# New order of the GRU steps across the four batch lanes, and new placement of the logits units carried beside them

A Trainium2 kernel in raw Bass, reviewed for correctness before it was run.

## The reference

~~~python
import numpy as np
import jax
import jax.numpy as jnp
def _softmax(x, axis=-1):
    return jax.nn.softmax(x, axis=axis)
def _gelu(x):
    return jax.nn.gelu(x, approximate=True)
def _silu(x):
    return jax.nn.silu(x)
def _sigmoid(x):
    return jax.nn.sigmoid(x)
def _layernorm(x, axis=-1, eps=1e-05):
    m = jnp.mean(x, axis=axis, keepdims=True)
    v = jnp.var(x, axis=axis, keepdims=True)
    return (x - m) / jnp.sqrt(v + eps)
def _scatter_add(tgt, idx, src, axis=0):
    return tgt.at[idx].add(src)
def _segment_sum(src, seg, n):
    return jax.ops.segment_sum(src, seg, n)
kernel_name = 'mk_rec_standalone_d1_rec_r8_c4306e'
def setup_inputs(seed: int=0):
    np.random.seed(seed)
    _w = jnp.asarray
    def _rec_inputs():
        import jax
        import jax.numpy as jnp
        _rk = jax.random.key(seed)
        r_input_ids = jnp.stack([jax.random.randint(jax.random.fold_in(jax.random.fold_in(_rk, 1), 0), (2048,), 106, 99921, jnp.int32), jax.random.randint(jax.random.fold_in(jax.random.fold_in(_rk, 1), 1), (2048,), 89, 99959, jnp.int32), jax.random.randint(jax.random.fold_in(jax.random.fold_in(_rk, 1), 2), (2048,), 2, 99940, jnp.int32), jax.random.randint(jax.random.fold_in(jax.random.fold_in(_rk, 1), 3), (2048,), 316, 99943, jnp.int32), jax.random.randint(jax.random.fold_in(jax.random.fold_in(_rk, 1), 4), (2048,), 169, 99593, jnp.int32), jax.random.randint(jax.random.fold_in(jax.random.fold_in(_rk, 1), 5), (2048,), 329, 99969, jnp.int32), jax.random.randint(jax.random.fold_in(jax.random.fold_in(_rk, 1), 6), (2048,), 114, 12496, jnp.int32), jax.random.randint(jax.random.fold_in(jax.random.fold_in(_rk, 1), 7), (2048,), 50, 99981, jnp.int32), jax.random.randint(jax.random.fold_in(jax.random.fold_in(_rk, 1), 8), (2048,), 92, 99987, jnp.int32), jax.random.randint(jax.random.fold_in(jax.random.fold_in(_rk, 1), 9), (2048,), 300, 99932, jnp.int32), jax.random.randint(jax.random.fold_in(jax.random.fold_in(_rk, 1), 10), (2048,), 24, 99983, jnp.int32), jax.random.randint(jax.random.fold_in(jax.random.fold_in(_rk, 1), 11), (2048,), 217, 99967, jnp.int32), jax.random.randint(jax.random.fold_in(jax.random.fold_in(_rk, 1), 12), (2048,), 96, 99965, jnp.int32), jax.random.randint(jax.random.fold_in(jax.random.fold_in(_rk, 1), 13), (2048,), 27, 99951, jnp.int32), jax.random.randint(jax.random.fold_in(jax.random.fold_in(_rk, 1), 14), (2048,), 333, 99890, jnp.int32), jax.random.randint(jax.random.fold_in(jax.random.fold_in(_rk, 1), 15), (2048,), 233, 99819, jnp.int32), jax.random.randint(jax.random.fold_in(jax.random.fold_in(_rk, 1), 16), (2048,), 104, 99995, jnp.int32), jax.random.randint(jax.random.fold_in(jax.random.fold_in(_rk, 1), 17), (2048,), 49, 99405, jnp.int32), jax.random.randint(jax.random.fold_in(jax.random.fold_in(_rk, 1), 18), (2048,), 173, 99990, jnp.int32), jax.random.randint(jax.random.fold_in(jax.random.fold_in(_rk, 1), 19), (2048,), 68, 99908, jnp.int32), jax.random.randint(jax.random.fold_in(jax.random.fold_in(_rk, 1), 20), (2048,), 58, 12490, jnp.int32), jax.random.randint(jax.random.fold_in(jax.random.fold_in(_rk, 1), 21), (2048,), 25, 99874, jnp.int32), jax.random.randint(jax.random.fold_in(jax.random.fold_in(_rk, 1), 22), (2048,), 14, 99866, jnp.int32), jax.random.randint(jax.random.fold_in(jax.random.fold_in(_rk, 1), 23), (2048,), 97, 99829, jnp.int32), jax.random.randint(jax.random.fold_in(jax.random.fold_in(_rk, 1), 24), (2048,), 185, 99903, jnp.int32), jax.random.randint(jax.random.fold_in(jax.random.fold_in(_rk, 1), 25), (2048,), 142, 99974, jnp.int32), jax.random.randint(jax.random.fold_in(jax.random.fold_in(_rk, 1), 26), (2048,), 64, 99770, jnp.int32), jax.random.randint(jax.random.fold_in(jax.random.fold_in(_rk, 1), 27), (2048,), 32, 99905, jnp.int32), jax.random.randint(jax.random.fold_in(jax.random.fold_in(_rk, 1), 28), (2048,), 89, 12462, jnp.int32), jax.random.randint(jax.random.fold_in(jax.random.fold_in(_rk, 1), 29), (2048,), 35, 99994, jnp.int32), jax.random.randint(jax.random.fold_in(jax.random.fold_in(_rk, 1), 30), (2048,), 203, 99911, jnp.int32), jax.random.randint(jax.random.fold_in(jax.random.fold_in(_rk, 1), 31), (2048,), 3, 99940, jnp.int32), jax.random.randint(jax.random.fold_in(jax.random.fold_in(_rk, 1), 32), (2048,), 15, 99969, jnp.int32), jax.random.randint(jax.random.fold_in(jax.random.fold_in(_rk, 1), 33), (2048,), 565, 99947, jnp.int32), jax.random.randint(jax.random.fold_in(jax.random.fold_in(_rk, 1), 34), (2048,), 221, 99937, jnp.int32), jax.random.randint(jax.random.fold_in(jax.random.fold_in(_rk, 1), 35), (2048,), 48, 99687, jnp.int32), jax.random.randint(jax.random.fold_in(jax.random.fold_in(_rk, 1), 36), (2048,), 85, 99979, jnp.int32), jax.random.randint(jax.random.fold_in(jax.random.fold_in(_rk, 1), 37), (2048,), 12, 12454, jnp.int32), jax.random.randint(jax.random.fold_in(jax.random.fold_in(_rk, 1), 38), (2048,), 37, 12499, jnp.int32), jax.random.randint(jax.random.fold_in(jax.random.fold_in(_rk, 1), 39), (2048,), 113, 99917, jnp.int32), jax.random.randint(jax.random.fold_in(jax.random.fold_in(_rk, 1), 40), (2048,), 6, 12492, jnp.int32), jax.random.randint(jax.random.fold_in(jax.random.fold_in(_rk, 1), 41), (2048,), 81, 99796, jnp.int32), jax.random.randint(jax.random.fold_in(jax.random.fold_in(_rk, 1), 42), (2048,), 37, 99799, jnp.int32), jax.random.randint(jax.random.fold_in(jax.random.fold_in(_rk, 1), 43), (2048,), 18, 99979, jnp.int32), jax.random.randint(jax.random.fold_in(jax.random.fold_in(_rk, 1), 44), (2048,), 146, 99921, jnp.int32), jax.random.randint(jax.random.fold_in(jax.random.fold_in(_rk, 1), 45), (2048,), 19, 12498, jnp.int32), jax.random.randint(jax.random.fold_in(jax.random.fold_in(_rk, 1), 46), (2048,), 67, 99859, jnp.int32), jax.random.randint(jax.random.fold_in(jax.random.fold_in(_rk, 1), 47), (2048,), 88, 12486, jnp.int32), jax.random.randint(jax.random.fold_in(jax.random.fold_in(_rk, 1), 48), (2048,), 199, 99913, jnp.int32), jax.random.randint(jax.random.fold_in(jax.random.fold_in(_rk, 1), 49), (2048,), 60, 99900, jnp.int32)], axis=1)
        r_input_mask = jax.random.randint(jax.random.fold_in(_rk, 2), (2048, 50), 1, 2, jnp.int32)
        return (r_input_ids, r_input_mask)
    r_input_ids, r_input_mask = _rec_inputs()
    def _L0_rec_setup():
        import jax, jax.numpy as jnp
        import numpy as np
        V = 12500
        H = 128
        B = 1024
        T = 50
        def _gru_scan(x, kernel, rec_kernel, bias):
            b_i, b_r = (bias[0], bias[1])
            xp = jnp.einsum('bth,hk->btk', x, kernel) + b_i
            def step(h, xt):
                rec = h @ rec_kernel + b_r
                xz, xr, xh = jnp.split(xt, 3, axis=-1)
                rz, rr, rh = jnp.split(rec, 3, axis=-1)
                z = jax.nn.sigmoid(xz + rz)
                r = jax.nn.sigmoid(xr + rr)
                hh = jnp.tanh(xh + r * rh)
                h_new = z * h + (1.0 - z) * hh
                return (h_new, h_new)
            h0 = jnp.zeros((x.shape[0], rec_kernel.shape[0]), dtype=x.dtype)
            _, hs = jax.lax.scan(step, h0, jnp.swapaxes(xp, 0, 1))
            return jnp.swapaxes(hs, 0, 1)
        key = jax.random.key(seed)
        k1, k2, k3, k4 = jax.random.split(key, 4)
        input_ids = jax.random.randint(k1, (B, T), 0, V + 1, dtype=jnp.int64)
        input_mask = jnp.ones((B, T), dtype=jnp.int64)
        emb_table = jax.random.normal(k2, (V + 1, H), dtype=jnp.float32) * 0.05
        gru_kernel = jax.random.normal(k3, (H, 3 * H), dtype=jnp.float32) * 0.05
        gru_rec_kernel = jax.random.normal(k4, (H, 3 * H), dtype=jnp.float32) * 0.05
        gru_bias = jnp.zeros((2, 3 * H), dtype=jnp.float32)
        return {'input_ids': input_ids, 'input_mask': input_mask, 'emb_table': emb_table, 'gru_kernel': gru_kernel, 'gru_rec_kernel': gru_rec_kernel, 'gru_bias': gru_bias}
    _L0_rec_all = _L0_rec_setup()
    _L0_rec_in = {k: v for k, v in _L0_rec_all.items() if k in ('emb_table', 'gru_kernel', 'gru_rec_kernel', 'gru_bias')}
    del _L0_rec_all
    return {'r_input_ids': r_input_ids, 'r_input_mask': r_input_mask, 'L0_rec_emb_table': _L0_rec_in['emb_table'], 'L0_rec_gru_kernel': _L0_rec_in['gru_kernel'], 'L0_rec_gru_rec_kernel': _L0_rec_in['gru_rec_kernel'], 'L0_rec_gru_bias': _L0_rec_in['gru_bias']}
def reference(r_input_ids, r_input_mask, L0_rec_emb_table, L0_rec_gru_kernel, L0_rec_gru_rec_kernel, L0_rec_gru_bias):
    import jax
    import jax.numpy as jnp
    def _L0_rec_ref(input_ids, input_mask, emb_table, gru_kernel, gru_rec_kernel, gru_bias):
        import jax, jax.numpy as jnp
        import numpy as np
        V = 12500
        H = 128
        B = 1024
        T = 50
        def _gru_scan(x, kernel, rec_kernel, bias):
            b_i, b_r = (bias[0], bias[1])
            xp = jnp.einsum('bth,hk->btk', x, kernel) + b_i
            def step(h, xt):
                rec = h @ rec_kernel + b_r
                xz, xr, xh = jnp.split(xt, 3, axis=-1)
                rz, rr, rh = jnp.split(rec, 3, axis=-1)
                z = jax.nn.sigmoid(xz + rz)
                r = jax.nn.sigmoid(xr + rr)
                hh = jnp.tanh(xh + r * rh)
                h_new = z * h + (1.0 - z) * hh
                return (h_new, h_new)
            h0 = jnp.zeros((x.shape[0], rec_kernel.shape[0]), dtype=x.dtype)
            _, hs = jax.lax.scan(step, h0, jnp.swapaxes(xp, 0, 1))
            return jnp.swapaxes(hs, 0, 1)
        x = emb_table[input_ids]
        hs = _gru_scan(x, gru_kernel, gru_rec_kernel, gru_bias)
        lengths = jnp.sum(input_mask, axis=1).astype(jnp.int32)
        last = jnp.take_along_axis(hs, (lengths - 1)[:, None, None], axis=1)[:, 0]
        logits = last @ emb_table.T
        return logits
    y = _L0_rec_ref(r_input_ids, r_input_mask, L0_rec_emb_table, L0_rec_gru_kernel, L0_rec_gru_rec_kernel, L0_rec_gru_bias)
    return y
_drawn_inputs = setup_inputs
def setup_inputs(seed=0):
    import zlib
    import numpy as np
    out = dict(_drawn_inputs(seed))
    spreads = {'L0_rec_gru_bias': (0.0, 0.1)}
    factors = {}
    for name, (base, spread) in spreads.items():
        noise = np.random.default_rng([zlib.crc32(name.encode()), seed]).standard_normal(out[name].shape)
        drawn = base * np.exp(spread * noise) if base else spread * noise
        out[name] = jnp.asarray(drawn.astype(out[name].dtype))
    for name, factor in factors.items():
        out[name] = (out[name] * factor).astype(out[name].dtype)
    return out
~~~

## The kernel before

This version passed the check below.

~~~python
from contextlib import ExitStack
from dataclasses import dataclass
import concourse.bass as bass
from concourse import mybir
F32 = mybir.dt.float32
F32R = mybir.dt.float32r
I32 = mybir.dt.int32
U32 = mybir.dt.uint32
ALU = mybir.AluOpType
ACT = mybir.ActivationFunctionType
AX = mybir.AxisListType
P = 128
LANE = 512
HALF = LANE // 2
LANES = 4
CHUNK = 512
BANK = 512
BIG = 1.0e30
HUGE = 3.0e38
COPIES = 128
@dataclass
class Block:
    lane: int
    c0: int
    width: int
    t: int
    prev: int
    slots: list
    uses: list
    freed: int
    split: bool = False
    parts: int = 0
    vocab: int = -1
    pair: int = -1
@dataclass
class Pair:
    tile: int
    v0: int
    width: int
    parts: int
def schedule(T):
    lanes = [(lane, 0, LANE) for lane in range(LANES)]
    a, b = (3, 0, HALF), (3, HALF, HALF)
    order = [lanes[0], lanes[1]] * T + [lanes[2], a, lanes[2], b] * (T // 2) + [a, b] * (T - T // 2)
    return order, 2 * T, lambda g: g >= 2 * T, [range(0, 4), range(4, 6), range(6, 8)]
def plan(T, chunks):
    order, split_from, carries, groups = schedule(T)
    RING = 8
    taken = [0] * (2 * LANES)
    latest = [-1] * (2 * LANES)
    filled, user = [0] * RING, [-1] * RING
    blocks, place = [], 0
    for g, (lane, c0, width) in enumerate(order):
        halves = range(2 * lane + c0 // HALF, 2 * lane + (c0 + width) // HALF)
        t = taken[halves[0]]
        assert all(taken[h] == t for h in halves)
        slots = [(place + i) % RING for i in range(len(halves))]
        place += len(halves)
        freed = max(user[s] for s in slots)
        for s in slots:
            filled[s] += 1
            user[s] = g
        blocks.append(Block(lane, c0, width, t, max(latest[h] for h in halves), slots, [filled[s] for s in slots], freed))
        blocks[g].split = g >= split_from and t > 0
        for h in halves:
            taken[h] += 1
            latest[h] = g
    assert all(n == T for n in taken)
    follower, parts = [None] * (2 * LANES), 0
    wanted = [False] * len(blocks)
    for g in reversed(range(len(blocks))):
        b = blocks[g]
        for h in range(2 * b.lane + b.c0 // HALF, 2 * b.lane + (b.c0 + b.width) // HALF):
            if follower[h] is None or blocks[follower[h]].split:
                wanted[g] = True
            follower[h] = g
    for g, b in enumerate(blocks):
        if wanted[g]:
            parts += 1
            b.parts = parts
    for i in range(len(chunks)):
        blocks[4 * i].vocab = i
    pairs, carriers = [], [g for g in range(len(blocks)) if carries(g)]
    for group in groups:
        for i, (v0, width) in enumerate(chunks):
            for h in group:
                u = len(pairs)
                pairs.append(Pair(2 * h, v0, width, blocks[latest[h]].parts if i == 0 else 0))
                if u < len(carriers):
                    assert latest[h] < carriers[u] and carriers[u] > 4 * len(chunks) - 4
                    blocks[carriers[u]].pair = u
    assert len(pairs) == 2 * LANES * len(chunks)
    return blocks, pairs, len(carriers)
def gru_logits(nc, ids, mask, emb, w_in, w_rec, bias, out):
    B, T = ids.shape
    V, H = emb.shape
    G = 3 * H
    NT = B // P
    TPL = LANE // P
    SETS = 2
    FULL = V // CHUNK
    REST = V - FULL * CHUNK
    TPC = CHUNK // P
    VP = V + V % 2
    SLOTS = 4
    STORES = 4
    PUTS = 4
    UPP = 2
    WHOLE = [(j, P) for j in range(TPC)]
    RAGGED = [(j, min(P, REST - j * P)) for j in range((REST + P - 1) // P)]
    CHUNKS = [(FULL * CHUNK, REST)] + [(c * CHUNK, CHUNK) for c in range(FULL)]
    FREEZE = V + COPIES
    assert H == P and B == LANES * LANE and len(RAGGED) == 2
    blocks, pairs, BESIDE = plan(T, CHUNKS)
    table = nc.dram_tensor("gate_table", [FREEZE + 1, G], F32).ap()
    out_v = out.rearrange("(p n) v -> p n v", n=NT)
    with ExitStack() as ctx:
        def sb(name, shape, dt=F32):
            return ctx.enter_context(nc.sbuf_tensor(name, shape, dt))
        def psum(name, shape):
            return ctx.enter_context(nc.psum_tensor(name, shape, F32))
        def sem(name):
            return ctx.enter_context(nc.semaphore(name))
        ident = sb("ident", [P, P], F32R)
        w_in_sb = sb("w_in_sb", [P, G])
        w_in_hi = sb("w_in_hi", [P, G], F32R)
        w_in_lo = sb("w_in_lo", [P, G], F32R)
        w_rec_sb = sb("w_rec_sb", [P, G])
        w_rec_hi = sb("w_rec_hi", [P, G], F32R)
        w_rec_lo = sb("w_rec_lo", [P, G], F32R)
        bias_sb = sb("bias_sb", [P, 2, 3])
        zr_bias = sb("zr_bias", [P, 2])
        warm = sb("warm", [P, SETS])
        nan_row = sb("nan_row", [P, NT])
        index = sb("index", [P, NT, T], U32)
        gathered = sb("gathered", [P, STORES, TPC, G], F32R)
        state = sb("state", [P, LANES, LANE])
        state_hi = sb("state_hi", [P, LANES, LANE], F32R)
        state_lo = sb("state_lo", [P, LANES, LANE], F32R)
        table_rows = sb("table_rows", [P, STORES, TPC, G])
        emb_rows = sb("emb_rows", [P, SLOTS, TPC, H])
        embT_hi = sb("embT_hi", [P, VP], F32R)
        embT_lo = sb("embT_lo", [P, VP], F32R)
        logits = sb("logits", [P, PUTS * UPP, CHUNK])
        length = sb("length", [P, NT])
        last = sb("last", [P, NT])
        wrap = sb("wrap", [P, NT])
        bad = sb("bad", [P, NT])
        copy_int = sb("copy_int", [P, 1], I32)
        copy_f = sb("copy_f", [P, 1])
        steps_sb = table_rows[:].rearrange("p k n g -> p (k n g)")[:, 0:3 * SETS * LANE].rearrange("p (a b c) -> p a b c", a=3, b=SETS)
        r_sb, cand, kept = steps_sb[:, 0], steps_sb[:, 1], steps_sb[:, 2]
        rowsT_hi = state_hi[:, 2:4]
        rowsT_lo = state_lo[:, 2:4]
        freeze_row = state[0:1, 2, 0:G]
        scratch = logits[:].rearrange("p n v -> p (n v)")
        ids_sb = scratch[:, 0:NT * T].bitcast(I32)
        mask_sb = scratch[:, NT * T:2 * NT * T].bitcast(I32)
        row_f = scratch[:, 2 * NT * T:3 * NT * T]
        flag_f = scratch[:, 3 * NT * T:4 * NT * T]
        t_int = scratch[:, 4 * NT * T:(4 * NT + 1) * T].bitcast(I32)
        t_f32 = scratch[:, (4 * NT + 1) * T:(4 * NT + 2) * T]
        z_ps = psum("z_ps", [P, SETS, BANK])
        r_ps = psum("r_ps", [P, SETS, BANK])
        c_ps = psum("c_ps", [P, SETS, BANK])
        x_ps = psum("x_ps", [P, 2, CHUNK])
        s_ids = sem("s_ids")
        s_w_in = sem("s_w_in")
        s_small = sem("s_small")
        s_zeroed = sem("s_zeroed")
        s_ident = sem("s_ident")
        s_iota = sem("s_iota")
        s_bias = sem("s_bias")
        s_w_in_parts = sem("s_w_in_parts")
        s_w_rec_parts = sem("s_w_rec_parts")
        s_math = sem("s_math")
        s_freeze_row = sem("s_freeze_row")
        s_freeze_out = sem("s_freeze_out")
        s_copies = sem("s_copies")
        s_emb = [sem(f"s_emb{s}") for s in range(SLOTS)]
        s_rowsT_ps = sem("s_rowsT_ps")
        s_rowsT_hi = sem("s_rowsT_hi")
        s_rowsT_lo = sem("s_rowsT_lo")
        s_proj = sem("s_proj")
        s_proj_dve = sem("s_proj_dve")
        s_proj_act = sem("s_proj_act")
        s_table = [sem(f"s_table{k}") for k in range(STORES)]
        s_gather = [sem(f"s_gather{s}") for s in range(2 * STORES)]
        s_turned = sem("s_turned")
        s_rec = sem("s_rec")
        s_z_in = sem("s_z_in")
        s_r = sem("s_r")
        s_z = sem("s_z")
        s_scaled = sem("s_scaled")
        s_cand = sem("s_cand")
        s_kept = sem("s_kept")
        s_new = sem("s_new")
        s_start = sem("s_start")
        s_state = sem("s_state")
        s_state_hi = sem("s_state_hi")
        s_state_lo = sem("s_state_lo")
        s_rows = sem("s_rows")
        s_rowsT = sem("s_rowsT")
        s_hi = sem("s_hi")
        s_lo = sem("s_lo")
        s_unit = sem("s_unit")
        s_copied = [sem(f"s_copied{j}") for j in range(UPP)]
        s_out = [sem(f"s_out{p}") for p in range(PUTS)]
        def tiles_at(i):
            return RAGGED if i == 0 else WHOLE
        def width_at(i):
            return CHUNKS[i][1]
        def rows_at(rows, i):
            return rows[bass.ds(CHUNKS[i][0], CHUNK), :].rearrange("(p n) h -> p n h", n=TPC)
        def ragged_rows(j, m):
            return slice(FULL * CHUNK + j * P, FULL * CHUNK + j * P + m)
        def tiles_made(i):
            before = 0 if i == 0 else len(RAGGED) + TPC * (i - 1)
            return before, before // 2
        def stores_of(k, i):
            return len(range(k, i, STORES)) + (len(RAGGED) - 1 if k == 0 and i > 0 else 0)
        def tile_rows(slot, n):
            return gathered[:, slot // 2, 2 * (slot % 2) + n]
        def tiles_of(b):
            first = b.lane * TPL + b.c0 // P
            return [(n, b.slots[n // 2], n % 2, first + n) for n in range(b.width // P)]
        def chunk_rows(i):
            return emb[bass.ds(CHUNKS[i][0], CHUNK), :].rearrange("(n p) h -> p n h", p=P)
        block = ctx.enter_context(nc.Block())
        @block.sync
        def _(sp):
            sp.dma_start(w_in_sb[:], w_in).then_inc(s_w_in, 16)
            def load_rows(i):
                s = i % SLOTS
                if i == 0:
                    for j, m in RAGGED:
                        sp.dma_start(emb_rows[0:m, 0, j, :], emb[ragged_rows(j, m), :]).then_inc(s_emb[0], 16)
                else:
                    sp.dma_start(emb_rows[:, s], rows_at(emb, i)).then_inc(s_emb[s], 16)
            def store_rows(i):
                k = i % STORES
                sp.wait_ge(s_proj_dve, tiles_made(i + 1)[1])
                sp.wait_ge(s_proj_act, tiles_made(i + 1)[1])
                if i > 0:
                    sp.dma_start(rows_at(table, i), table_rows[:, k]).then_inc(s_table[k], 16)
                    return
                for j, m in RAGGED:
                    sp.dma_start(table[ragged_rows(j, m), :], table_rows[0:m, 0, j, :]).then_inc(s_table[0], 16)
                j, m = RAGGED[-1]
                last_row = table_rows[m - 1:m, 0, j, :].rearrange("p (a g) -> p a g", a=1)
                sp.dma_start(table[V:V + COPIES, :].rearrange("(a n) g -> a n g", a=1),
                             last_row.to_broadcast([1, COPIES, G])).then_inc(s_copies, 16)
            for i in range(SLOTS):
                load_rows(i)
            sp.dma_start(ids_sb, ids.rearrange("(p n) t -> p (n t)", n=NT)).then_inc(s_ids, 16)
            sp.dma_start(mask_sb, mask.rearrange("(p n) t -> p (n t)", n=NT)).then_inc(s_ids, 16)
            sp.dma_start(w_rec_sb[:], w_rec).then_inc(s_small, 16)
            with nc.allow_non_contiguous_dma(reason="768 words of bias, once"):
                for k in range(2):
                    sp.dma_start(bias_sb[:, k, :], bias[k].rearrange("(g p) -> p g", p=P)).then_inc(s_small, 16)
            sp.wait_ge(s_freeze_row, 2)
            sp.dma_start(table[FREEZE:FREEZE + 1, :], freeze_row).then_inc(s_freeze_out, 16)
            for i in range(len(CHUNKS)):
                if i + SLOTS < len(CHUNKS):
                    sp.wait_ge(s_rowsT_ps, i + 1)
                    load_rows(i + SLOTS)
                store_rows(i)
            sp.wait_ge(s_rowsT_ps, len(CHUNKS))
            for j, m in RAGGED:
                sp.dma_start(emb_rows[0:m, 0, j, :], emb[ragged_rows(j, m), :]).then_inc(s_rows, 16)
            for i in range(1, len(CHUNKS)):
                sp.wait_ge(s_rowsT, i)
                sp.dma_start(emb_rows[:, 0], chunk_rows(i)).then_inc(s_rows, 16)
            for u, pair in enumerate(pairs):
                p = u % PUTS
                for j in range(UPP):
                    sp.wait_ge(s_copied[j], u + 1)
                sp.dma_start(out_v[:, pair.tile:pair.tile + UPP, bass.ds(pair.v0, pair.width)],
                             logits[:, p * UPP:(p + 1) * UPP, 0:pair.width]).then_inc(s_out[p], 16)
            for p in range(PUTS):
                sp.wait_ge(s_out[p], 16 * len(range(p, len(pairs), PUTS)))
        @block.gpsimd
        def _(pool):
            nc.gpsimd.memset(ident[:].bitcast(F32), 0.0).then_inc(s_zeroed, 1)
            nc.gpsimd.iota(t_int, pattern=[[1, T]], base=0, channel_multiplier=0).then_inc(s_iota, 1)
            nc.gpsimd.iota(copy_int[:], pattern=[[0, 1]], base=1, channel_multiplier=1).then_inc(s_iota, 1)
            pool.wait_ge(s_zeroed, 1)
            nc.gpsimd.affine_select(out=ident[:], in_=ident[:].bitcast(F32), compare_op=ALU.not_equal, fill=1.0, base=0,
                                    pattern=[[-1, P]], channel_multiplier=1).then_inc(s_ident, 1)
            if VP > V:
                nc.gpsimd.memset(embT_hi[:, V:VP].bitcast(F32), 0.0)
                nc.gpsimd.memset(embT_lo[:, V:VP].bitcast(F32), 0.0)
            for lane in range(2):
                nc.gpsimd.memset(state[:, lane], 0.0).then_inc(s_start, 1)
            for k in range(STORES):
                pool.wait_ge(s_table[k], 16 * stores_of(k, len(CHUNKS)))
            pool.wait_ge(s_freeze_out, 16)
            pool.wait_ge(s_copies, 16)
            pool.wait_ge(s_math, MATH_STEPS)
            for b in blocks:
                if b.freed >= 0:
                    pool.wait_ge(s_turned, b.freed + 1)
                for _, slot, n, tile in tiles_of(b):
                    nc.gpsimd.indirect_dma_start(
                        tile_rows(slot, n).bitcast(F32), None, table,
                        bass.IndirectOffsetOnAxis(ap=index[:, tile, b.t:b.t + 1], axis=0)).then_inc(s_gather[slot], 16)
        @block.tensor
        def _(pe):
            pe.wait_ge(s_ident, 1)
            def turn_rows(bank, slot, tiles):
                for j, m in tiles:
                    turned = nc.tensor.transpose(x_ps[:, bank, j * P:j * P + m], emb_rows[0:m, slot, j, :],
                                                 ident[0:m, 0:m].bitcast(F32))
                return turned
            def transpose_rows(i):
                pe.wait_ge(s_emb[i % SLOTS], 16 * (len(range(i % SLOTS, i + 1, SLOTS)) + (i % SLOTS == 0) * (len(RAGGED) - 1)))
                if i >= 2:
                    pe.wait_ge(s_rowsT_lo, i - 1)
                turn_rows(i % 2, i % SLOTS, tiles_at(i)).then_inc(s_rowsT_ps, 1)
            def project(i):
                pe.wait_ge(s_rowsT_lo, i + 1)
                for j, m in tiles_at(i):
                    if i > 0 and j < len(tiles_at(i - 1)):
                        pe.wait_ge((s_proj_dve, s_proj_act)[j % 2], tiles_made(i - 1)[1] + j // 2 + 1)
                    bank = (z_ps, r_ps)[j // 2][0:m, j % 2, 0:G]
                    high = rowsT_hi[:, i % 2, j * P:j * P + m]
                    low = rowsT_lo[:, i % 2, j * P:j * P + m]
                    nc.tensor.matmul(bank, high, w_in_hi[:], start=True, stop=False)
                    nc.tensor.matmul(bank, high, w_in_lo[:], start=False, stop=False)
                    nc.tensor.matmul(bank, low, w_in_hi[:], start=False, stop=True).then_inc(s_proj, 1)
            transpose_rows(0)
            transpose_rows(1)
            pe.wait_ge(s_w_in_parts, 2)
            for i in range(len(CHUNKS)):
                project(i)
                if i + 2 < len(CHUNKS):
                    transpose_rows(i + 2)
            pe.wait_ge(s_small, 16 * 3)
            pe.wait_ge(s_w_rec_parts, 2)
            pe.wait_ge(s_proj_dve, tiles_made(len(CHUNKS))[1])
            pe.wait_ge(s_proj_act, tiles_made(len(CHUNKS))[1])
            def add_rows(bank, b, gate, first):
                for n, slot, k, _ in tiles_of(b):
                    turned = nc.tensor.matmul(bank[:, n * P:(n + 1) * P].bitcast(F32R),
                                              tile_rows(slot, k)[:, gate * H:(gate + 1) * H],
                                              ident[:], is_transpose=True, start=(first and n == 0), stop=True,
                                              skip_group_check=True)
                return turned
            def add_state(bank, h, gate, first):
                return nc.tensor.matmul(bank, w_rec_sb[:, gate * H:(gate + 1) * H], h, start=first, stop=True,
                                        skip_group_check=True)
            def add_high(bank, high, gate, first):
                cols = slice(gate * H, (gate + 1) * H)
                nc.tensor.matmul(bank, w_rec_hi[:, cols], high, start=first, stop=True, skip_group_check=True)
                return nc.tensor.matmul(bank, w_rec_lo[:, cols], high, start=False, stop=True, skip_group_check=True)
            def add_low(bank, low, gate):
                return nc.tensor.matmul(bank, w_rec_hi[:, gate * H:(gate + 1) * H], low, start=False, stop=True,
                                        skip_group_check=True)
            def vocabulary(i):
                pe.wait_ge(s_rows, 16 * (len(RAGGED) + i))
                if i > 0:
                    pe.wait_ge(s_lo, i)
                turn_rows(0, 0, tiles_at(i)).then_inc(s_rowsT, 1)
            def unit(pair, j, bank):
                even = pair.width + pair.width % 2
                lane, n = (pair.tile + j) // TPL, (pair.tile + j) % TPL
                high = state_hi[:, lane, n * P:(n + 1) * P]
                low = state_lo[:, lane, n * P:(n + 1) * P]
                nc.tensor.matmul(bank[:, 0:even], high, embT_hi[:, bass.ds(pair.v0, even)], start=True, stop=False)
                nc.tensor.matmul(bank[:, 0:even], high, embT_lo[:, bass.ds(pair.v0, even)], start=False, stop=False)
                nc.tensor.matmul(bank[:, 0:even], low, embT_hi[:, bass.ds(pair.v0, even)],
                                 start=False, stop=True).then_inc(s_unit, 1)
            def unit_beside(u, j):
                pair = pairs[u]
                if u == 0:
                    pe.wait_ge(s_lo, len(CHUNKS))
                else:
                    pe.wait_ge(s_copied[j], u)
                if pair.parts and j == 0:
                    pe.wait_ge(s_state_lo, pair.parts)
                unit(pair, j, x_ps[:, j])
            def step(g, b):
                h, high, low = (s[:, b.lane, b.c0:b.c0 + b.width] for s in (state, state_hi, state_lo))
                z_bank, r_bank, c_bank = (t[:, g % SETS, 0:b.width] for t in (z_ps, r_ps, c_ps))
                for slot, use in zip(b.slots, b.uses):
                    pe.wait_ge(s_gather[slot], 16 * 2 * use)
                pe.wait_ge(s_z, g + 1)
                add_rows(r_bank, b, 1, True)
                if b.t == 0:
                    pe.wait_ge(s_start, 2 if b.lane < 2 else 4)
                if g >= SETS:
                    pe.wait_ge(s_state, max(b.prev, g - SETS) + 1)
                if not b.split:
                    add_state(r_bank, h, 1, False).then_inc(s_rec, 1)
                    add_state(c_bank, h, 2, True).then_inc(s_rec, 1)
                    add_rows(z_bank, b, 0, True)
                    add_state(z_bank, h, 0, False).then_inc(s_z_in, 1)
                else:
                    pe.wait_ge(s_state_hi, blocks[b.prev].parts)
                    add_high(r_bank, high, 1, False)
                    add_high(c_bank, high, 2, True)
                    pe.wait_ge(s_state_lo, blocks[b.prev].parts)
                    add_low(r_bank, low, 1).then_inc(s_rec, 1)
                    add_low(c_bank, low, 2).then_inc(s_rec, 1)
                    add_rows(z_bank, b, 0, True)
                    add_high(z_bank, high, 0, False)
                    add_low(z_bank, low, 0).then_inc(s_z_in, 1)
                if b.vocab >= 0:
                    vocabulary(b.vocab)
                if b.pair >= 0:
                    unit_beside(b.pair, 0)
                    if b.width < LANE:
                        unit_beside(b.pair, 1)
                pe.wait_ge(s_scaled, g + 1)
                add_rows(c_bank, b, 2, False).then_inc(s_turned, 1)
                if b.pair >= 0 and b.width == LANE:
                    unit_beside(b.pair, 1)
            for g, b in enumerate(blocks):
                step(g, b)
            for u in range(BESIDE, len(pairs)):
                i, pair = u - BESIDE, pairs[u]
                for j in range(UPP):
                    if i != 1:
                        pe.wait_ge(s_copied[j], u if i == 0 else u - 1)
                    if i == 1 and j == 0:
                        pe.wait_ge(s_state, len(blocks))
                    if pair.parts and j == 0:
                        pe.wait_ge(s_state_lo, pair.parts)
                    unit(pair, j, (x_ps, z_ps)[i % 2][:, j])
        @block.scalar
        def _(act):
            def table_high(i):
                act.wait_ge(s_rowsT_ps, i + 1)
                if i >= 2:
                    act.wait_ge(s_proj, tiles_made(i - 1)[0])
                nc.scalar.copy(rowsT_hi[:, i % 2, 0:width_at(i)], x_ps[:, i % 2, 0:width_at(i)]).then_inc(s_rowsT_hi, 1)
            def table_tiles(i):
                for j, m in tiles_at(i)[1::2]:
                    act.wait_ge(s_proj, tiles_made(i)[0] + j + 1)
                    if i >= STORES and j == 1:
                        act.wait_ge(s_table[i % STORES], 16 * stores_of(i % STORES, i))
                        if i == STORES:
                            act.wait_ge(s_copies, 16)
                    nc.scalar.copy(table_rows[0:m, i % STORES, j, :], (z_ps, r_ps)[j // 2][0:m, 1, 0:G]).then_inc(s_proj_act, 1)
            table_high(0)
            for i in range(len(CHUNKS)):
                if i + 1 < len(CHUNKS):
                    table_high(i + 1)
                table_tiles(i)
            act.wait_ge(s_bias, 1)
            for b in range(SETS):
                nc.scalar.activation(warm[:, b:b + 1], zr_bias[:, b:b + 1], ACT.Sigmoid).then_inc(s_z, 1)
            def high_part(i):
                v0, width = CHUNKS[i]
                act.wait_ge(s_rowsT, i + 1)
                nc.scalar.copy(embT_hi[:, bass.ds(v0, width)], x_ps[:, 0, 0:width]).then_inc(s_hi, 1)
            def copy_unit(u, j, bank):
                pair, p = pairs[u], u % PUTS
                act.wait_ge(s_unit, UPP * u + j + 1)
                if u >= PUTS:
                    act.wait_ge(s_out[p], 16 * (u // PUTS))
                nc.scalar.activation(logits[:, p * UPP + j, 0:pair.width], bank[:, 0:pair.width], ACT.Identity,
                                     bias=nan_row[:, pair.tile + j:pair.tile + j + 1]).then_inc(s_copied[j], 1)
            def gate(g, b):
                r, new = r_sb[:, g % SETS, 0:b.width], cand[:, g % SETS, 0:b.width]
                r_bank, z_bank, c_bank = (t[:, g % SETS, 0:b.width] for t in (r_ps, z_ps, c_ps))
                act.wait_ge(s_rec, 2 * g + 1)
                nc.scalar.activation(r, r_bank, ACT.Sigmoid, bias=zr_bias[:, 1:2]).then_inc(s_r, 1)
                act.wait_ge(s_z_in, g + 1)
                nc.scalar.activation(z_bank, z_bank, ACT.Sigmoid, bias=zr_bias[:, 0:1]).then_inc(s_z, 1)
                if b.vocab >= 0:
                    high_part(b.vocab)
                if b.pair >= 0 and b.width < LANE:
                    for j in range(UPP):
                        copy_unit(b.pair, j, x_ps[:, j])
                act.wait_ge(s_turned, g + 1)
                nc.scalar.activation(new, c_bank, ACT.Tanh, bias=bias_sb[:, 0, 2:3]).then_inc(s_cand, 1)
                if b.pair >= 0 and b.width == LANE:
                    for j in range(UPP):
                        copy_unit(b.pair, j, x_ps[:, j])
            for g, b in enumerate(blocks):
                gate(g, b)
            for u in range(BESIDE, len(pairs)):
                copy_unit(u, 0, (x_ps, z_ps)[(u - BESIDE) % 2][:, 0])
        @block.vector
        def _(dve):
            nc.vector.memset(freeze_row[:, 0:H], BIG).then_inc(s_freeze_row, 1)
            nc.vector.memset(freeze_row[:, H:G], 0.0).then_inc(s_freeze_row, 1)
            def split(high, low, whole, s_parts):
                nc.vector.tensor_copy(high, whole).then_inc(s_parts, 1)
                dve.wait_ge(s_parts, 1)
                nc.vector.tensor_tensor(low, whole, high.bitcast(F32), ALU.subtract).then_inc(s_parts, 1)
            dve.wait_ge(s_w_in, 16)
            split(w_in_hi[:], w_in_lo[:], w_in_sb[:], s_w_in_parts)
            def table_low(i):
                dve.wait_ge(s_rowsT_hi, i + 1)
                k, width = i % 2, width_at(i)
                nc.vector.tensor_tensor(rowsT_lo[:, k, 0:width], x_ps[:, k, 0:width], rowsT_hi[:, k, 0:width].bitcast(F32),
                                        ALU.subtract).then_inc(s_rowsT_lo, 1)
            def table_tiles(i):
                for j, m in tiles_at(i)[0::2]:
                    dve.wait_ge(s_proj, tiles_made(i)[0] + j + 1)
                    if i >= STORES and j == 0:
                        dve.wait_ge(s_table[i % STORES], 16 * stores_of(i % STORES, i))
                        if i == STORES:
                            dve.wait_ge(s_copies, 16)
                    nc.vector.tensor_copy(table_rows[0:m, i % STORES, j, :], (z_ps, r_ps)[j // 2][0:m, 0, 0:G]).then_inc(s_proj_dve, 1)
            def weights():
                dve.wait_ge(s_small, 16 * 3)
                nc.vector.tensor_tensor(zr_bias[:], bias_sb[:, 0, 0:2], bias_sb[:, 1, 0:2], ALU.add).then_inc(s_bias, 1)
                split(w_rec_hi[:], w_rec_lo[:], w_rec_sb[:], s_w_rec_parts)
            steps = [0]
            def chained(ins):
                steps[0] += 1
                ins.then_inc(s_math, 1)
                dve.wait_ge(s_math, steps[0])
            def last_positions():
                dve.wait_ge(s_ids, 32)
                dve.wait_ge(s_iota, 2)
                chained(nc.vector.tensor_copy(copy_f[:], copy_int[:]))
                chained(nc.vector.tensor_reduce(length[:], mask_sb.rearrange("p (n t) -> p n t", t=T), AX.X, ALU.add))
                chained(nc.vector.tensor_scalar(length[:], length[:], -1.0, None, ALU.add))
                chained(nc.vector.tensor_scalar(wrap[:], length[:], 0.0, float(T), ALU.is_lt, ALU.mult))
                chained(nc.vector.tensor_tensor(last[:], length[:], wrap[:], ALU.add))
            def nan_rows():
                chained(nc.vector.tensor_scalar(bad[:], last[:], 0.0, None, ALU.is_lt))
                chained(nc.vector.tensor_scalar(wrap[:], last[:], float(T - 1), None, ALU.is_gt))
                chained(nc.vector.tensor_tensor(bad[:], bad[:], wrap[:], ALU.add))
                chained(nc.vector.tensor_scalar(bad[:], bad[:], HUGE, HUGE, ALU.mult, ALU.mult))
                chained(nc.vector.tensor_tensor(nan_row[:], bad[:], bad[:], ALU.subtract))
            def token_rows():
                chained(nc.vector.tensor_copy(row_f, ids_sb))
                chained(nc.vector.tensor_scalar(flag_f, row_f, 0.0, float(V), ALU.is_lt, ALU.mult))
                chained(nc.vector.tensor_tensor(row_f, row_f, flag_f, ALU.add))
                chained(nc.vector.tensor_scalar(flag_f, row_f, float(V - 1), copy_f[:, 0:1], ALU.is_gt, ALU.mult))
                chained(nc.vector.tensor_scalar(row_f, row_f, 0.0, float(V - 1), ALU.max, ALU.min))
                chained(nc.vector.tensor_tensor(row_f, row_f, flag_f, ALU.add))
            def behind_last():
                chained(nc.vector.tensor_copy(t_f32, t_int))
                chained(nc.vector.tensor_tensor(flag_f.rearrange("p (n t) -> p n t", t=T),
                                        t_f32.rearrange("p (a t) -> p a t", a=1).to_broadcast([P, NT, T]),
                                        last[:].rearrange("p (n a) -> p n a", a=1).to_broadcast([P, NT, T]), ALU.is_gt))
                chained(nc.vector.scalar_tensor_tensor(out=index[:].rearrange("p n t -> p (n t)"), in0=flag_f,
                                                       scalar=float(FREEZE), in1=row_f, op0=ALU.mult, op1=ALU.max))
            between = {1: weights, 2: last_positions, 3: nan_rows, 5: token_rows, 7: behind_last}
            table_low(0)
            for i in range(len(CHUNKS)):
                if i + 1 < len(CHUNKS):
                    table_low(i + 1)
                table_tiles(i)
                if i in between:
                    between[i]()
            assert steps[0] == MATH_STEPS
            def state_parts(g, b):
                h, high, low = (s[:, b.lane, b.c0:b.c0 + b.width] for s in (state, state_hi, state_lo))
                dve.wait_ge(s_state, g + 1)
                nc.vector.tensor_copy(high, h).then_inc(s_state_hi, 1)
                dve.wait_ge(s_state_hi, b.parts)
                nc.vector.tensor_tensor(low, h, high.bitcast(F32), ALU.subtract).then_inc(s_state_lo, 1)
            def low_part(i):
                v0, width = CHUNKS[i]
                dve.wait_ge(s_hi, i + 1)
                nc.vector.tensor_tensor(embT_lo[:, bass.ds(v0, width)], x_ps[:, 0, 0:width],
                                        embT_hi[:, bass.ds(v0, width)].bitcast(F32), ALU.subtract).then_inc(s_lo, 1)
            def update(g, b):
                h = state[:, b.lane, b.c0:b.c0 + b.width]
                z, r, new, kept_b, c_bank = (t[:, g % SETS, 0:b.width] for t in (z_ps, r_sb, cand, kept, c_ps))
                dve.wait_ge(s_rec, 2 * g + 2)
                dve.wait_ge(s_r, g + 1)
                nc.vector.scalar_tensor_tensor(out=c_bank, in0=c_bank, scalar=bias_sb[:, 1, 2:3], in1=r,
                                               op0=ALU.add, op1=ALU.mult).then_inc(s_scaled, 1)
                if g > 0 and blocks[g - 1].parts:
                    state_parts(g - 1, blocks[g - 1])
                dve.wait_ge(s_z, g + 1 + SETS)
                nc.vector.tensor_tensor(kept_b, z, h, ALU.mult).then_inc(s_kept, 1)
                if b.vocab >= 0:
                    low_part(b.vocab)
                dve.wait_ge(s_cand, g + 1)
                nc.vector.scalar_tensor_tensor(out=c_bank, in0=z, scalar=-1.0, in1=new, op0=ALU.add, op1=ALU.mult).then_inc(s_new, 1)
                dve.wait_ge(s_kept, g + 1)
                dve.wait_ge(s_new, g + 1)
                nc.vector.tensor_tensor(h, kept_b, c_bank, ALU.subtract).then_inc(s_state, 1)
            for g, b in enumerate(blocks):
                update(g, b)
                if g == 3:
                    for lane in range(2, 4):
                        nc.vector.memset(state[:, lane], 0.0).then_inc(s_start, 1)
            state_parts(len(blocks) - 1, blocks[-1])
            for u in range(BESIDE, len(pairs)):
                pair, p = pairs[u], u % PUTS
                dve.wait_ge(s_unit, UPP * u + 2)
                if u >= PUTS:
                    dve.wait_ge(s_out[p], 16 * (u // PUTS))
                nc.vector.tensor_scalar(logits[:, p * UPP + 1, 0:pair.width], (x_ps, z_ps)[(u - BESIDE) % 2][:, 1, 0:pair.width],
                                        nan_row[:, pair.tile + 1:pair.tile + 2], None, ALU.add).then_inc(s_copied[1], 1)
MATH_STEPS = 5 + 5 + 6 + 3
_INS = ['r_input_ids', 'r_input_mask', 'L0_rec_emb_table', 'L0_rec_gru_kernel', 'L0_rec_gru_rec_kernel',
        'L0_rec_gru_bias']
def kernel(**inputs):
    import numpy as _np
    import concourse.bacc as _bacc
    from concourse import mybir as _mybir
    from concourse.bass_utils import run_bass_kernel_spmd as _run
    nc = _bacc.Bacc("TRN2", target_bir_lowering=False, num_devices=1)
    arrays, args = {}, []
    for name in _INS:
        a = _np.ascontiguousarray(inputs[name])
        arrays[f"in_{name}_dram"] = a
        args.append(nc.dram_tensor(f"in_{name}_dram", a.shape, _mybir.dt.from_np(a.dtype), kind="ExternalInput").ap())
    shape = (inputs['r_input_ids'].shape[0], inputs['L0_rec_emb_table'].shape[0])
    args.append(nc.dram_tensor("out_0_dram", shape, F32, kind="ExternalOutput").ap())
    gru_logits(nc, *args)
    r = _run(nc, [arrays], core_ids=[0])
    return r.results[0]["out_0_dram"]
~~~

## The change

The change staggers the four batch lanes so that each lane's final state is ready while another lane still has steps to run. Lane 0 runs first as two alternating halves. Lane 1 then runs at full width beside lane 2's halves, lane 2 finishes at full width beside lane 3's halves, and lane 3 finishes alone in halves. The logits of lanes 0, 1 and 2 are carried beside the steps of the lanes that follow, so 150 of the 200 output pairs overlap with the recurrence. On half-width blocks the second logits unit moves behind the candidate gate's rows, so that it no longer delays the tanh.

~~~diff
--- before.py
+++ after.py
@@ -38,12 +38,30 @@
     v0: int
     width: int
     parts: int
 def schedule(T):
-    lanes = [(lane, 0, LANE) for lane in range(LANES)]
-    a, b = (3, 0, HALF), (3, HALF, HALF)
-    order = [lanes[0], lanes[1]] * T + [lanes[2], a, lanes[2], b] * (T // 2) + [a, b] * (T - T // 2)
-    return order, 2 * T, lambda g: g >= 2 * T, [range(0, 4), range(4, 6), range(6, 8)]
+    def halves(lane):
+        return [(lane, 0, HALF), (lane, HALF, HALF)]
+    half = T // 2
+    order = halves(0) * T
+    second = len(order)
+    for i in range(T):
+        order += [(1, 0, LANE), halves(2)[i % 2]]
+    third = len(order)
+    for i in range(T - half):
+        order += [(2, 0, LANE), halves(3)[i % 2]]
+    fourth = len(order)
+    a, b = halves(3)
+    gone = [order.count(h) for h in (a, b)]
+    for i in range(gone[1], T):
+        order += [b, a] if gone[0] + i - gone[1] < T else [b]
+    def carries(g):
+        if g < second:
+            return False
+        if g < third:
+            return order[g][2] == LANE
+        return g < fourth or (g - fourth) % 3 != 2
+    return order, third, carries, [range(2 * lane, 2 * lane + 2) for lane in range(LANES)]
 def plan(T, chunks):
     order, split_from, carries, groups = schedule(T)
     RING = 8
     taken = [0] * (2 * LANES)
@@ -408,13 +426,11 @@
                 if b.vocab >= 0:
                     vocabulary(b.vocab)
                 if b.pair >= 0:
                     unit_beside(b.pair, 0)
-                    if b.width < LANE:
-                        unit_beside(b.pair, 1)
                 pe.wait_ge(s_scaled, g + 1)
                 add_rows(c_bank, b, 2, False).then_inc(s_turned, 1)
-                if b.pair >= 0 and b.width == LANE:
+                if b.pair >= 0:
                     unit_beside(b.pair, 1)
             for g, b in enumerate(blocks):
                 step(g, b)
             for u in range(BESIDE, len(pairs)):
@@ -470,15 +486,15 @@
                 nc.scalar.activation(z_bank, z_bank, ACT.Sigmoid, bias=zr_bias[:, 0:1]).then_inc(s_z, 1)
                 if b.vocab >= 0:
                     high_part(b.vocab)
                 if b.pair >= 0 and b.width < LANE:
-                    for j in range(UPP):
-                        copy_unit(b.pair, j, x_ps[:, j])
+                    copy_unit(b.pair, 0, x_ps[:, 0])
                 act.wait_ge(s_turned, g + 1)
                 nc.scalar.activation(new, c_bank, ACT.Tanh, bias=bias_sb[:, 0, 2:3]).then_inc(s_cand, 1)
-                if b.pair >= 0 and b.width == LANE:
-                    for j in range(UPP):
-                        copy_unit(b.pair, j, x_ps[:, j])
+                if b.pair >= 0:
+                    if b.width == LANE:
+                        copy_unit(b.pair, 0, x_ps[:, 0])
+                    copy_unit(b.pair, 1, x_ps[:, 1])
             for g, b in enumerate(blocks):
                 gate(g, b)
             for u in range(BESIDE, len(pairs)):
                 copy_unit(u, 0, (x_ps, z_ps)[(u - BESIDE) % 2][:, 0])
~~~

## The check

The check is the build for the chip, then a run in the instruction-level simulator with its race detector on. The run must end, and the outputs must be finite and agree with the reference within bounds. The ways it can end:

A. it passes
B. a data race: two accesses to the same memory (SBUF, PSUM or DRAM) that nothing orders, a PSUM bank conflict among them
C. a semaphore race: a wait that different increments can meet, or an increment or clear that is not ordered with a wait and can change what the wait sees
D. deadlock or hang: instructions wait on each other for ever, whether the build finds the cycle, the simulator stops, or the run times out
E. NaN or inf turns up in an output or on the way
F. wrong values: finite, but they differ from the reference by more than the check allows
G. a read of memory that was never written or still holds another tile's data, or an access out of bounds
H. the build refuses the kernel: no space, an operand or instruction that the hardware rules do not allow, or a check of the builder such as low-precision accumulation
I. the chip stops the program with an error

## The review, before the run

With T = 50, `schedule` gives these blocks:
- 0–99 are lane 0's halves.
- 100–199 are lane 1 at full width on even g and lane 2's halves on odd g.
- 200–249 are lane 2 at full width on even g and lane 3's halves on odd g.
- 250–324 are lane 3's halves, starting with `[b, a]`.

Every half is taken 50 times: lane 2 gets 25 + 25, and lane 3's halves get 13 + 37 and 12 + 38. Both assertions on `taken` hold. `split_from` is `third` = 200.

**Order of state parts (least trusted).** A split step on PE waits `pe.wait_ge(s_state_hi, blocks[b.prev].parts)` before its recurrent matmuls. DVE makes the parts of block g-1 only inside `update(g)`. There, `state_parts(g - 1, blocks[g - 1])` comes after `dve.wait_ge(s_rec, 2 * g + 2)`. A split block therefore needs `prev` ≤ g-2.
- The old order kept this everywhere, because lanes or halves always alternated.
- Block 250 is half b with prev 247, and block 251 is half a with prev 249. The `[b, a]` order keeps that seam safe.
- Block 200 is `(2, 0, LANE)`, covering halves 4 and 5. Half 4 was last run at i = 48, g = 197. Half 5 was last run at i = 49, g = 199. So `prev` = 199 = g-1, t = 25, and `split` is True.

The blocks up to 199 with parts are 98, 99, 197, 198 and 199, numbered 1 to 5.
- PE in step(200) passes `s_state` ≥ 200, because `update(199)` delivers it. It then waits for `s_state_hi` ≥ 5.
- DVE has delivered 4, the last from `state_parts(198)` in `update(199)`. It now waits in `update(200)` for `s_rec` ≥ 402.
- `s_rec` stands at 400. Its next increments are the two `add_low(...).then_inc(s_rec, 1)` of step(200), behind PE's wait.
- ACT waits in `gate(200)` for `s_rec` ≥ 401.

No other engine increments either semaphore. PE and DVE hold each other, which is the unsatisfiable set of waits that the Trainium skill's "Debugging Trainium Hangs" lists first.

A non-split block with prev = g-1 would only stall, since it waits on `s_state` alone. The fault needs both `split` and adjacency, and block 200 is the one place that has both.

**Checked and found safe up to block 200:**
- Gather ring: half blocks take one slot and full blocks two. `b.freed` waits on `s_turned`, and the counts `16 * 2 * use` match two DMAs per use.
- Gate banks: `s_z` and `s_state` with `max(b.prev, g - SETS)` order the reuse of `z_ps`, `r_ps` and `c_ps`.
- Initial state: lanes 0 and 1 wait for `s_start` ≥ 2. Blocks 101 and 103 wait for 4, which DVE delivers after `update(3)`.
- Vocabulary: blocks 0, 4, …, 96 use `x_ps` bank 0, each after block 0 waiting on `s_lo`. The first unit is at block 100 and waits `s_lo` ≥ 25.
- Carriers: 50 + 50 + 50 = 150. `latest[h] < carriers[u]` holds at u = 0 (98 < 100), u = 50 (198 < 200) and u = 100 (248 < 250), and `carriers[0]` = 100 > 96.
- Pair parts: u = 0 needs part 1, made in `update(99)`. u = 1 at block 102 needs part 2, made in `update(100)`. Neither closes a cycle.
- Split unit placement: on half blocks PE issues unit 0 before `s_scaled` and unit 1 after `s_turned`. ACT copies unit 0 before tanh and unit 1 after. Each `s_unit` count is met in the same order, and each bank's reuse waits on `s_copied[j]`.
- Output buffers: `s_out[p]` waits of `16 * (u // PUTS)` match the stores. The aliases of `logits`, `table_rows` and `state_hi` have been released before their new use.
- Numerics: the high/low split is unchanged and covers only blocks from 200 on. Half-width blocks already passed in the old version.
- Build: shapes and operand kinds are as before.

No earlier race was found, so the first failure is the stop at block 200.

Chances: A 2%, B 2%, C 1%, D 92%, E 0.5%, F 1%, G 0.5%, H 0.5%, I 0.5%.
Forecast: D

## The result

The version deadlocked.

~~~text
DeadlockException: Deadlock detected!
simulate(): machine quiescent with 34 timeline(s) still parked — deadlock:
  core 0 I-13377: parked on SemWait { wait: SyncWait { sync_type: semaphore, id: 136, ant_name: Some("s_rec"), wait_mode: sem_ge_imm, wait_value: Some(401), wait_reg: None }, receive_overhead_ns: 8 }
  core 0 I-13379: parked on DeviceAcquire { device: Engine { engine: Activation, component: WAIT_STAGE }, role: OTHER, parts: DeviceParts { mask: 65535, mode: 0 } }
  core 0 I-13381: parked on DeviceAcquire { device: Engine { engine: Activation, component: WAIT_STAGE }, role: OTHER, parts: DeviceParts { mask: 65535, mode: 0 } }
  core 0 I-13383: parked on DeviceAcquire { device: Engine { engine: Activation, component: WAIT_STAGE }, role: OTHER, parts: DeviceParts { mask: 65535, mode: 0 } }
  core 0 I-17168: parked on SemWait { wait: SyncWait { sync_type: semaphore, id: 136, ant_name: Some("s_rec"), wait_mode: sem_ge_imm, wait_value: Some(402), wait_reg: None }, receive_overhead_ns: 11 }
  core 0 I-2606: parked on SemWait { wait: SyncWait { sync_type: semaphore, id: 135, ant_name: Some("s_turned"), wait_mode: sem_ge_imm, wait_value: Some(201), wait_reg: None }, receive_overhead_ns: 8 }
  core 0 I-386: parked on SemWait { wait: SyncWait { sync_type: semaphore, id: 153, ant_name: Some("s_copied0"), wait_mode: sem_ge_imm, wait_value: Some(51), wait_reg: None }, receive_overhead_ns: 0 }
  core 0 I-7654: parked on DeviceAcquire { device: Engine { engine: PE, component: WAIT_STAGE }, role: OTHER, parts: DeviceParts { mask: 65535, mode: 0 } }
  core 0 I-7654: parked on SemWait { wait: SyncWait { sync_type: semaphore, id: 146, ant_name: Some("s_state_hi"), wait_mode: sem_ge_imm, wait_value: Some(5), wait_reg: None }, receive_overhead_ns: 29 }
  core 0 I-7655: parked on DeviceAcquire { device: Engine { engine: PE, component: WAIT_STAGE }, role: OTHER, parts: DeviceParts { mask: 65535, mode: 0 } }
  core 0 I-7656: parked on DeviceAcquire { device: Engine { engine: PE, component: WAIT_STAGE }, role: OTHER, parts: DeviceParts { mask: 65535, mode: 0 } }
  core 0 I-7657: parked on DeviceAcquire { device: Engine { engine: PE, component: WAIT_STAGE }, role: OTHER, parts: DeviceParts { mask: 65535, mode: 0 } }
  core 0 I-7659: parked on DeviceAcquire { device: Engine { engine: PE, component: WAIT_STAGE }, role: OTHER, parts: DeviceParts { mask: 65535, mode: 0 } }
  core 0 I-7660: parked on DeviceAcquire { device: Engine { engine: PE, component: WAIT_STAGE }, role: OTHER, parts: DeviceParts { mask: 65535, mode: 0 } }
[cut]
~~~

## The repair

A later version passed the same check. Against the failing version:

~~~diff
--- before.py
+++ after.py
@@ -48,7 +48,7 @@
         order += [(1, 0, LANE), halves(2)[i % 2]]
     third = len(order)
     for i in range(T - half):
-        order += [(2, 0, LANE), halves(3)[i % 2]]
+        order += [halves(3)[i % 2], (2, 0, LANE)]
     fourth = len(order)
     a, b = halves(3)
     gone = [order.count(h) for h in (a, b)]
~~~

## Why

The fault is the seam that `schedule` makes between its second and third sections. It meets the order in which PE and DVE use the state parts.

**The seam.** With T = 50, `order += [(1, 0, LANE), halves(2)[i % 2]]` ends at g = 199 with lane 2's second half. The third section, `order += [(2, 0, LANE), halves(3)[i % 2]]`, opens at g = 200 with lane 2 at full width. So block 200 follows its own predecessor directly: `prev` = 199, t = 25. Because `split_from` is now `third` = 200, `split` is True.

**The numbers.** The blocks up to 199 that get parts are 98, 99, 197, 198 and 199, numbered 1 to 5. Block 200 therefore needs 5.

**The order on each engine.**
- PE, step(200): it issues `add_rows(r_bank, b, 1, True)`, passes `s_state` ≥ 200, then reaches `pe.wait_ge(s_state_hi, blocks[b.prev].parts)` with value 5. Behind that wait, in program order, stand the two `add_low(...).then_inc(s_rec, 1)`.
- DVE, update(200): it first waits `dve.wait_ge(s_rec, 2 * g + 2)`, which is 402. Behind that wait stands `state_parts(g - 1, blocks[g - 1])`, which would raise `s_state_hi` from 4 to 5.

PE holds the increments DVE needs, and DVE holds the one PE needs. No other instruction raises either semaphore that far.

**The message agrees.** `s_state_hi` is parked at 5 on PE, and `s_rec` at 402, DVE's value for g = 200. `s_rec` at 401 is ACT in gate(200), `2 * g + 1`. The other semaphore waits shown follow from block 200 not finishing. `s_turned` at 201 is Pool's wait for a slot last used by block 200. `s_copied0` at 51 is SP's store of pair 50, the pair block 200 carries.

**The repair.** The whole diff is one line, `order += [halves(3)[i % 2], (2, 0, LANE)]`. Block 200 becomes lane 3's first half with t = 0, so it is not split and its recurrent matmuls wait for no parts. Pair 50, which it carries, waits for part 4, made in update(199). PE finishes its `s_rec` increments, DVE passes 402 in update(200) and then makes part 5 for block 199. Lane 2 at full width is now block 201 with `prev` = 199 = g-2, and its wait can be met.

The rest of the section keeps the distance. Lane 2 recurs every two blocks and each lane 3 half every four. At the next seam, block 250 is half b with `prev` 246 and block 251 is half a with `prev` 248. Pair 100 sits on block 250 and needs lane 2's last block, now 249, so the assertion still holds. It waits for that block's parts only after step(250) has issued its `s_rec` increments.

This is a cure: no wait was removed or weakened, and the cyclic order no longer arises. `carries`, the fourth section and the moved `unit_beside` and `copy_unit` calls are untouched and have nothing to do with the fault.

**Not settled.** The rule itself, that a split block needs `prev` ≤ g-2, is still not asserted in `plan`. Making the parts before the `s_rec` wait in `update` would be another way out; not run.

## On a chip

It would hang on the chip too, since both waits are plain semaphore waits that no instruction elsewhere can satisfy and each engine's increment lies behind its own wait. This rests on the code and on the Trainium skill's "Debugging Trainium Hangs", which names an unsatisfiable set of semaphore waits as a cause of hangs at the kernel level; no chip run is shown.

## The review in hindsight

The review was right, and the run stopped at the place and the values it gave: `s_state_hi` at 5 on PE, `s_rec` at 402 on DVE and 401 on ACT.

The deciding step was reading where DVE makes the parts: "DVE makes the parts of block g-1 only inside `update(g)`", behind the `s_rec` wait. From that it drew a rule on distance, "A split block therefore needs `prev` ≤ g-2", and applied it at the seams of the new order. It cleared block 250 and found block 200.

It also saw that adjacency alone would only stall a block that is not split, because such a block waits on `s_state` and not on the parts. The repair does not rest on this: lane 3's first half, now directly after block 199, has t = 0 and no predecessor. No real flaw stands out in the steps that led to the forecast.

## What to carry to other kernels

When a change reorders work that a fixed software pipeline consumes, find the smallest distance between a producer and its consumer that the pipeline assumes, and check it at every seam between sections as well as inside the loops. Here a consumer one block after its producer deadlocked, because the producer's follow-up work was issued inside the next block, behind a wait for increments that the consumer gave only after it had that work. For each wait, list what the other engine must pass in program order before it reaches the matching increment. Here the assertions on totals and on carriers held and did not see the fault.
